# Moving a third of the one-hot row matching from the Vector engine to the Scalar engine in the sorting phase

A Trainium2 kernel in raw Bass, reviewed for correctness before it was run.

## The reference

~~~python
import numpy as np
import jax
import jax.numpy as jnp
def _softmax(x, axis=-1):
    return jax.nn.softmax(x, axis=axis)
def _gelu(x):
    return jax.nn.gelu(x, approximate=True)
def _silu(x):
    return jax.nn.silu(x)
def _sigmoid(x):
    return jax.nn.sigmoid(x)
def _layernorm(x, axis=-1, eps=1e-05):
    m = jnp.mean(x, axis=axis, keepdims=True)
    v = jnp.var(x, axis=axis, keepdims=True)
    return (x - m) / jnp.sqrt(v + eps)
def _scatter_add(tgt, idx, src, axis=0):
    return tgt.at[idx].add(src)
def _segment_sum(src, seg, n):
    return jax.ops.segment_sum(src, seg, n)
kernel_name = 'mk_gps_d1_gnn_r8_4f2f99'
def setup_inputs(seed: int=0):
    np.random.seed(seed)
    _w = jnp.asarray
    def _rec_inputs():
        import jax
        import jax.numpy as jnp
        _gk = jax.random.key(seed)
        x = -0.0002117 + 1 * jax.random.normal(jax.random.fold_in(_gk, 1), (12500, 256), jnp.float32)
        src = jax.random.randint(jax.random.fold_in(_gk, 2), (200000,), 0, 12500, jnp.int32)
        dst = jax.random.randint(jax.random.fold_in(_gk, 3), (200000,), 0, 12500, jnp.int32)
        _o = jnp.argsort(dst, stable=True)
        src = src[_o]
        dst = dst[_o]
        edge_weight = jax.random.uniform(jax.random.fold_in(_gk, 12), (200000,), jnp.float32, 0.0, 1)
        return (x, src, dst, edge_weight)
    x, src, dst, edge_weight = _rec_inputs()
    def _L0_gnn_setup():
        import jax, jax.numpy as jnp
        import numpy as np
        N_NODES = 12500
        N_EDGES = 400000
        IN_F = 256
        OUT_F = 256
        key = jax.random.key(seed)
        k1, k2, k3, k4, k5, k6 = jax.random.split(key, 6)
        H = jax.random.normal(k1, (N_NODES, IN_F), dtype=jnp.float32)
        row = jax.random.randint(k2, (N_EDGES,), 0, N_NODES)
        col = jax.random.randint(k3, (N_EDGES,), 0, N_NODES)
        edge_index = jnp.stack([row, col], axis=0)
        edge_vals = jax.random.uniform(k4, (N_EDGES,), dtype=jnp.float32)
        stdv = 1.0 / np.sqrt(OUT_F)
        W = jax.random.uniform(k5, (IN_F, OUT_F), dtype=jnp.float32, minval=-stdv, maxval=stdv)
        b = jax.random.uniform(k6, (OUT_F,), dtype=jnp.float32, minval=-stdv, maxval=stdv)
        return {'H': H, 'edge_index': edge_index, 'edge_vals': edge_vals, 'W': W, 'b': b}
    _L0_gnn_all = _L0_gnn_setup()
    _L0_gnn_in = {k: v for k, v in _L0_gnn_all.items() if k in ('W', 'b')}
    del _L0_gnn_all
    def _L0_mix_setup():
        import jax, jax.numpy as jnp
        import numpy as np
        NUM_HEADS = 8
        key = jax.random.key(seed)
        ks = jax.random.split(key, 5)
        B, N, C = (8, 2048, 256)
        x = jax.random.normal(ks[0], (B, N, C), dtype=jnp.float32)
        Wq = jax.random.normal(ks[1], (C, C), dtype=jnp.float32) * 0.02
        Wkv = jax.random.normal(ks[2], (2 * C, C), dtype=jnp.float32) * 0.02
        Wproj = jax.random.normal(ks[3], (C, C), dtype=jnp.float32) * 0.02
        bproj = jnp.zeros((C,), dtype=jnp.float32)
        return {'x': x, 'Wq': Wq, 'Wkv': Wkv, 'Wproj': Wproj, 'bproj': bproj}
    _L0_mix_all = _L0_mix_setup()
    _L0_mix_in = {k: v for k, v in _L0_mix_all.items() if k in ('Wq', 'Wkv', 'Wproj', 'bproj')}
    del _L0_mix_all
    def _L0_ffn_setup():
        import jax, jax.numpy as jnp
        import numpy as np
        D_MODEL = 256
        EXPERT_DIM = 512
        NUM_EXPERTS = 8
        TOP_K = 2
        SEQ_LEN = 256
        BATCH = 2
        key = jax.random.key(seed)
        ks = jax.random.split(key, 8)
        s = 0.02
        x = jax.random.normal(ks[0], (SEQ_LEN, BATCH, D_MODEL), dtype=jnp.float32)
        Wg = jax.random.normal(ks[1], (D_MODEL, NUM_EXPERTS), dtype=jnp.float32) * s
        bg = jax.random.normal(ks[2], (NUM_EXPERTS,), dtype=jnp.float32) * s
        bias = jnp.zeros((NUM_EXPERTS,), dtype=jnp.float32)
        W1 = jax.random.normal(ks[3], (NUM_EXPERTS, D_MODEL, EXPERT_DIM), dtype=jnp.float32) * s
        b1 = jax.random.normal(ks[4], (NUM_EXPERTS, EXPERT_DIM), dtype=jnp.float32) * s
        W2 = jax.random.normal(ks[5], (NUM_EXPERTS, EXPERT_DIM, D_MODEL), dtype=jnp.float32) * s
        b2 = jax.random.normal(ks[6], (NUM_EXPERTS, D_MODEL), dtype=jnp.float32) * s
        return {'x': x, 'Wg': Wg, 'bg': bg, 'bias': bias, 'W1': W1, 'b1': b1, 'W2': W2, 'b2': b2}
    _L0_ffn_all = _L0_ffn_setup()
    _L0_ffn_in = {k: v for k, v in _L0_ffn_all.items() if k in ('Wg', 'bg', 'bias', 'W1', 'b1', 'W2', 'b2')}
    del _L0_ffn_all
    return {'x': x, 'src': src, 'dst': dst, 'edge_weight': edge_weight, 'L0_gnn_W': _L0_gnn_in['W'], 'L0_gnn_b': _L0_gnn_in['b'], 'L0_mix_Wq': _L0_mix_in['Wq'], 'L0_mix_Wkv': _L0_mix_in['Wkv'], 'L0_mix_Wproj': _L0_mix_in['Wproj'], 'L0_mix_bproj': _L0_mix_in['bproj'], 'L0_ffn_Wg': _L0_ffn_in['Wg'], 'L0_ffn_bg': _L0_ffn_in['bg'], 'L0_ffn_bias': _L0_ffn_in['bias'], 'L0_ffn_W1': _L0_ffn_in['W1'], 'L0_ffn_b1': _L0_ffn_in['b1'], 'L0_ffn_W2': _L0_ffn_in['W2'], 'L0_ffn_b2': _L0_ffn_in['b2']}
def reference(x, src, dst, edge_weight, L0_gnn_W, L0_gnn_b, L0_mix_Wq, L0_mix_Wkv, L0_mix_Wproj, L0_mix_bproj, L0_ffn_Wg, L0_ffn_bg, L0_ffn_bias, L0_ffn_W1, L0_ffn_b1, L0_ffn_W2, L0_ffn_b2):
    import jax
    import jax.numpy as jnp
    def _L0_gnn_ref(H, edge_index, edge_vals, W, b):
        import jax, jax.numpy as jnp
        import numpy as np
        N_NODES = 12500
        N_EDGES = 400000
        IN_F = 256
        OUT_F = 256
        HW = H @ W
        row, col = (edge_index[0], edge_index[1])
        msgs = edge_vals[:, None] * HW[col]
        AHW = jax.ops.segment_sum(msgs, row, num_segments=N_NODES)
        return AHW + b
    def _L0_mix_ref(x, Wq, Wkv, Wproj, bproj):
        import jax, jax.numpy as jnp
        import numpy as np
        NUM_HEADS = 8
        B, N, C = x.shape
        h = NUM_HEADS
        d = C // h
        q = jnp.einsum('bnc,oc->bno', x, Wq).reshape(B, N, h, d).transpose(0, 2, 1, 3)
        kv = jnp.einsum('bnc,oc->bno', x, Wkv).reshape(B, N, 2, h, d)
        k = kv[:, :, 0].transpose(0, 2, 1, 3)
        v = kv[:, :, 1].transpose(0, 2, 1, 3)
        q = jax.nn.elu(q) + 1.0
        k = jax.nn.elu(k) + 1.0
        k_sum = k.sum(axis=2)
        D_inv = 1.0 / jnp.maximum(jnp.einsum('bhnd,bhd->bhn', q, k_sum), 1e-06)
        context = jnp.einsum('bhnd,bhne->bhde', k, v)
        attn = jnp.einsum('bhnd,bhde->bhne', q, context) * D_inv[..., None]
        out = attn.transpose(0, 2, 1, 3).reshape(B, N, C)
        out = jnp.einsum('bnc,oc->bno', out, Wproj) + bproj
        return out
    def _L0_ffn_ref(x, Wg, bg, bias, W1, b1, W2, b2):
        import jax, jax.numpy as jnp
        import numpy as np
        D_MODEL = 256
        EXPERT_DIM = 512
        NUM_EXPERTS = 8
        TOP_K = 2
        SEQ_LEN = 256
        BATCH = 2
        x_flat = x.reshape(-1, D_MODEL)
        gate_logits = x_flat @ Wg + bg + bias
        topk_vals, topk_idx = jax.lax.top_k(gate_logits, TOP_K)
        topk_w = jax.nn.softmax(topk_vals, axis=-1)
        combine = (jax.nn.one_hot(topk_idx, NUM_EXPERTS, dtype=x.dtype) * topk_w[..., None]).sum(axis=1)
        h = jax.nn.relu(jnp.einsum('td,edh->teh', x_flat, W1) + b1)
        y = jnp.einsum('teh,ehd->ted', h, W2) + b2
        out = jnp.einsum('ted,te->td', y, combine)
        return out.reshape(x.shape)
    edge_index = jnp.stack([src, dst])
    xn = _layernorm(x, axis=-1)
    x = x + _L0_gnn_ref(xn, edge_index, edge_weight, L0_gnn_W, L0_gnn_b) + _L0_mix_ref(xn[None], L0_mix_Wq, L0_mix_Wkv, L0_mix_Wproj, L0_mix_bproj)[0]
    x = x + _L0_ffn_ref(_layernorm(x, axis=-1)[None], L0_ffn_Wg, L0_ffn_bg, L0_ffn_bias, L0_ffn_W1, L0_ffn_b1, L0_ffn_W2, L0_ffn_b2)[0]
    return x
_drawn_inputs = setup_inputs
def setup_inputs(seed=0):
    import zlib
    import numpy as np
    out = dict(_drawn_inputs(seed))
    spreads = {'L0_mix_bproj': (0.0, 0.1), 'L0_ffn_bias': (0.0, 0.288)}
    factors = {'L0_mix_Wq': 8.0,
     'L0_mix_Wkv': 8.0,
     'L0_mix_Wproj': 8.0,
     'L0_ffn_bg': 7.191,
     'L0_ffn_b1': 22.746,
     'L0_ffn_b2': 6.529}
    for name, (base, spread) in spreads.items():
        noise = np.random.default_rng([zlib.crc32(name.encode()), seed]).standard_normal(out[name].shape)
        drawn = base * np.exp(spread * noise) if base else spread * noise
        out[name] = jnp.asarray(drawn.astype(out[name].dtype))
    for name, factor in factors.items():
        out[name] = (out[name] * factor).astype(out[name].dtype)
    return out
~~~

## The kernel before

This version passed the check below.

Parts that the change does not touch are left out, as marked.

~~~python
from contextlib import ExitStack
from concourse.bass import DynSlice
class Steps:
    def __init__(self, eng, sem):
        self.eng, self.sem, self.base, self.count = eng, sem, 0, 0
    def done(self, instruction):
        instruction.then_inc(self.sem, 1)
        self.count += 1
    def settle(self):
        self.eng.wait_ge(self.sem, self.base + self.count)
    def mark(self):
        return self.base + self.count
    def reach(self, mark):
        self.eng.wait_ge(self.sem, mark)
def load_offsets(eng, name, row, first, count, top):
    registers = name if isinstance(name, list) else [eng.alloc_register(f"{name}{i}") for i in range(count)]
    eng.load(registers, row[0:1, first:first + count] if isinstance(first, int) else row[0:1, DynSlice(first, count)])
    return [eng.snap(r, min_val=0, max_val=top) for r in registers]
def gps_layer(nc, x, src, dst, edge_weight, gnn_W, gnn_b, mix_Wq, mix_Wkv, mix_Wproj, mix_bproj,
              ffn_Wg, ffn_bg, ffn_bias, ffn_W1, ffn_b1, ffn_W2, ffn_b2, out):
    import concourse.bass as bass
    from concourse import mybir
    F32, BF16, I32 = mybir.dt.float32, mybir.dt.bfloat16, mybir.dt.int32
    ALU, ACT, AX = mybir.AluOpType, mybir.ActivationFunctionType, mybir.AxisListType.X
    ds = bass.ds
    Offset = bass.IndirectOffsetOnAxis
    P = 128
    N, C = x.shape
    E = src.shape[0]
    KC = C // P
    NB = -(-N // P)
    LAST = N - (NB - 1) * P
    PAIRS = NB // 2
    HEADS, HD = 8, 32
    EXPERTS, _, HID = ffn_W1.shape
    KH = HID // P
    EPS = 1e-5
    NG = -(-E // P)
    GC = 21
    K = -(-NG // GC)
    NGP = K * GC
    SEG = -(-NG // P)
    NCOL = SEG * P
    FULL_SEG = NG // P
    TAIL = NG - FULL_SEG * P
    TAIL_FULL = (E - FULL_SEG * P * P) // P
    TAIL_REST = E - FULL_SEG * P * P - TAIL_FULL * P
    STEP = 3
    M = K // STEP
    GS = STEP * GC
    CG = GC * P
    R = 32
    G8 = 8
    PER = R // G8
    SLOTS = P * R
    PIECES = 4
    PAD = 1 << 14
    assert NB * 2 * (G8 - 1) + CG <= SLOTS and K % STEP == 0 and NCOL >= NGP and M % 5 == 0 and TAIL_REST
    SET, SETS, RING = 4, 4, 8
    TT = -(-((NG * P + NB * (P - 1)) // P) // SET) * SET
    RSEG = -(-TT // P)
    TC = RSEG * P
    LIST = 1 << (TC * P // G8 + SLOTS // G8 - 1).bit_length()
    PART_MAX = 4
    TSETS = TT // SET
    CONTEXT_SETS, MIX_SETS = 3, 5
    CONTEXT_FIRST = RING
    WEIGHT_FIRST = CONTEXT_FIRST + CONTEXT_SETS * PAIRS
    MIX_FIRST = WEIGHT_FIRST + SETS
    MIX_END = MIX_FIRST + MIX_SETS * PAIRS
    AHEAD_SETS, AHEAD_SEG = RING, 3
    EARLY_FILL = 10
    XG = 8
    XGROUPS = -(-NB // XG)
    assert MIX_END < TSETS and TSETS * SET <= TC and 2 * PAIRS == NB and PAIRS % 2 and RING == 2 * SETS
    SP_SPAN, SP_SET = 16, 27
    ACT_SPAN, ACT_SET = 20, 37
    SP_FETCHED = (TSETS - 1 - SP_SET) // SP_SPAN + 1
    ACT_FETCHED = (TSETS - 1 - ACT_SET) // ACT_SPAN + 1
    SP_TILE, ACT_TILE = SP_SET * SET + SET - 1, ACT_SET * SET + SET - 1
# ... lines 81 to 83 left out
    FETCHED = SP_FETCHED + ACT_FETCHED
    TURN = 7
    TB = 2 * TURN
    TURNS = PAIRS // TURN
    CR = C + 4
    BT = C + KH + 4
    UNITS = (2 * N + EXPERTS * (2 * P - 1)) // (2 * P)
    UNIT_FROM = [0] + [t * 4 * TURN * P // (2 * P) - (EXPERTS - 1) for t in range(1, TURNS)] + [UNITS]
    CHUNKS = [[(u, min(u + 4, UNIT_FROM[t + 1])) for u in range(UNIT_FROM[t], UNIT_FROM[t + 1], 4)] for t in range(TURNS)]
    CHUNK_OF = {u: (t, i, u - first) for t in range(TURNS) for i, (first, end) in enumerate(CHUNKS[t]) for u in range(first, end)}
    REGION = -(-(N + 2 * P) // (2 * P))
    BLANK_UNIT = EXPERTS * REGION
    DUMP = (BLANK_UNIT + 1) * 2 * P
    UNIT_RING = 4
    FIRST_PARTS, COUNT_AT = 2, [14, 30]
    ROUTE_FIRST, ROUTE_PACE, STEPS_PER_SLOT = 5, 10, 4
    SENDS = 4 * TURN
    SEND_AT = [None, None, 2] + [ROUTE_FIRST + ROUTE_PACE * (t - 3) + 7 for t in range(3, TURNS)]
    BLANKS_AT = UNIT_FROM[TURNS - 1] - 15
    TABLE_AT = [None, None] + [SEND_AT[t] + 8 for t in range(2, TURNS - 1)] + [SEND_AT[TURNS - 1] + 13]
    assert PAIRS == TURNS * TURN and UNITS <= P and KH == 4 and BLANKS_AT + 11 < UNIT_FROM[TURNS - 1]
    assert all(TABLE_AT[t] < UNIT_FROM[t] and SEND_AT[t] + 14 <= UNIT_FROM[t] + 1 for t in range(2, TURNS))
    assert N % P == LAST and NB % TB == 0 and EXPERTS == 8
    assert KC * HID == KH * C and NB % 4 == 2 and KC == 2 and 4 * C == 1024 and HID == 512
    h_table = nc.dram_tensor("h_table", (NB * P, C), F32, kind="Internal").ap()
    xt_dram = nc.dram_tensor("xt_dram", (PAIRS, P, KC * 2 * P), F32, kind="Internal").ap()
    lists = nc.dram_tensor("lists", (G8 * LIST, G8 * PIECES), BF16, kind="Internal").ap()
    block_dram = nc.dram_tensor("block_dram", (NCOL * P,), BF16, kind="Internal").ap()
    xtile_dram = nc.dram_tensor("xtile_dram", (TURNS, 3, P), I32, kind="Internal").ap()
    x_sorted = nc.dram_tensor("x_sorted", (DUMP + (2 + 2 * EXPERTS) * P, CR), F32, kind="Internal").ap()
    with ExitStack() as whole:
        def sem(name):
            return whole.enter_context(nc.semaphore(name))
        def sb(name, shape, dtype, scope=whole):
            return scope.enter_context(nc.sbuf_tensor(name, shape, dtype))
# ... lines 119 to 145 left out
        dest_i = sb("dest_i", [P, K, PER], I32, sorting)
        dest_f = sb("dest_f", [P, STEP, PER], F32, sorting)
        slot_group = sb("slot_group", [P, STEP, PER], F32, sorting)
        placed = sb("placed", [P, 4, P], BF16, sorting)
        zeros_list = sb("zeros_list", [P, C], F32, sorting)
        tri_f = sb("tri_f", [P, P], F32, sorting)
        diff_f = sb("diff_f", [P, P], F32, sorting)
        ident_s = sb("ident_s", [P, P], BF16, sorting)
        half_mask = sb("half_mask", [P, 2], BF16, sorting)
        iota_b = sb("iota_b", [P, NB], BF16, sorting)
        iota_q = sb("iota_q", [P, P], BF16, sorting)
        row_no = sb("row_no", [P, 1], F32, sorting)
        pos_i = sb("pos_i", [P, 3, GS], I32, sorting)
        pos_f = sb("pos_f", [P, GS], F32, sorting)
        q_pair = sb("q_pair", [P, GS, 2], BF16, sorting)
        r_pair = sb("r_pair", [P, GS, 2], BF16, sorting)
        gnn_w = sb("gnn_w", [P, KC, C], F32, sorting)
        bias_in = sb("bias_in", [P, 2, C], F32, sorting)
        x_buf = sb("x_buf", [P, 14, 2 * C], F32, sorting)
        row_sum = sb("row_sum", [P, NB], F32, sorting)
        row_neg = sb("row_neg", [P, NB], F32, sorting)
        row_sq = sb("row_sq", [P, NB], F32, sorting)
        row_scale = sb("row_scale", [P, NB], F32, sorting)
        row_shift = sb("row_shift", [P, NB], F32, sorting)
        row_tmp = sb("row_tmp", [P, 2, NB], F32, sorting)
# ... lines 171 to 180 left out
        counting.close()
        rows = sb("rows", [P, STEP, 3, CG // 3 + 2], BF16, sorting)
        hot_t = sb("hot_t", [P, STEP, CG], BF16, sorting)
        hot_q = sb("hot_q", [P, STEP, GC, P], BF16, sorting)
        hot_r = sb("hot_r", [P, GS, R], BF16, sorting)
# ... lines 186 to 190 left out
        LENT = NB // 7 - 3
# ... lines 192 to 277 left out
        bank = [whole.enter_context(nc.psum_tensor(f"bank{i}", [P, 512], F32)) for i in range(8)]
# ... lines 279 to 298 left out
        s_block_g = sem("s_block_g")
        s_hots = sem("s_hots")
        s_hots_read = sem("s_hots_read")
        s_counts = sem("s_counts")
        s_rank = sem("s_rank")
        s_words = sem("s_words")
        s_turned = sem("s_turned")
        s_turned_out = sem("s_turned_out")
        s_table_psum = sem("s_table_psum")
        s_tables = sem("s_tables")
        s_rows = [sem(f"s_rows{i}") for i in range(STEP)]
        s_hot_t = sem("s_hot_t")
        s_from_q = sem("s_from_q")
        s_looked = sem("s_looked")
        s_found = sem("s_found")
        s_dest = sem("s_dest")
        s_hot_w = sem("s_hot_w")
        s_placed = sem("s_placed")
        s_placed_out = sem("s_placed_out")
        s_listed = [sem(f"s_listed{i}") for i in range(4)]
        s_late = sem("s_late")
        s_read_back = [sem(f"s_read_back{i}") for i in range(2)]
        s_join_psum = sem("s_join_psum")
        s_joined = sem("s_joined")
        s_back_psum = sem("s_back_psum")
# ... lines 324 to 405 left out
        LISTED = [64 * len(range(i, K, 4)) for i in range(4)]
        PARTS = [(0, 1), (1, 5), (5, 9), (9, RSEG)]
# ... lines 408 to 438 left out
        STORED = [16 * len(range(i, PAIRS, 4)) for i in range(4)]
        N_SOURCE_LOADS, N_EDGE_LOADS = 3, 6
        TURNED = SEG + -(-SEG // 4)
        BANK_BATCHES = 512 // (2 * GS)
        @block.sync
        def _(sp):
# ... lines 445 to 454 left out
            def load_group(j):
                to = x_buf[:, j % 3 * 4:j % 3 * 4 + 4, :]
                if j < XGROUPS - 1:
                    sp.dma_start(to.rearrange("p g (u c) -> p (g u) c", u=2),
                                 x_full[:, XG * j:XG * (j + 1), :]).then_inc(s_x_group[j % 3], 16)
                else:
                    load_last_pair(sp, to[:, 0, :].rearrange("p (u c) -> p u c", u=2), s_x_group[j % 3])
            for j in range(3):
# ... lines 463 to 473 left out
            for h in range(G8):
                wide = lists[h * LIST:h * LIST + TC * P // G8, :].rearrange("(p t) c -> p (t c)", p=P)
                sp.dma_start(wide.rearrange("p (n c) -> p n c", c=2 * C),
                             zeros_list[:, 0:C].bitcast(BF16).unsqueeze(1).to_broadcast([P, TC * PIECES // (2 * C), 2 * C])).then_inc(s_zeroed, 16)
            def bring_rows(c):
                sp.dma_start(rows[0:NB, c % STEP, :, 0:CG // 3],
                             block_dram[c * CG:(c + 1) * CG].rearrange("(n j) -> n j", n=3).partition_broadcast(NB)).then_inc(s_rows[c % STEP], 16)
            sp.wait_ge(s_hots_read, M)
            sp.wait_ge(s_turned, TURNED)
            for c in range(STEP):
                bring_rows(c)
            for c in range(STEP, K):
                sp.wait_ge(s_hot_t, c - STEP + 1)
                bring_rows(c)
            for i in range(4):
                sp.wait_ge(s_listed[i], LISTED[i])
            by_list = lists.rearrange("(h r) c -> h r c", h=G8)
            def bring_list(seg):
                sp.dma_start(read_back[:, seg % 2, :, :],
                             by_list[:, seg * P * P // G8:(seg + 1) * P * P // G8, :].rearrange(
                                 "h (t g) c -> t h (g c)", t=P)).then_inc(s_read_back[seg % 2], 16)
            for slot in range(4):
                sp.wait_ge(s_xt_out[slot], STORED[slot])
                sp.wait_ge(s_h_out[slot], STORED[slot])
            for seg in range(RSEG):
# ... lines 499 to 511 left out
            def bring_x(pair):
                if pair >= 2:
                    sp.wait_ge(s_mix, pair - 1)
                if pair == PAIRS - 1:
                    load_last_pair(sp, x_in[:, pair % 2, :, :], s_x_in[pair % 2])
                else:
                    sp.dma_start(x_in[:, pair % 2, :, :], x_pairs[pair:pair + 1, :, :, :].rearrange("a p u c -> p (a u) c")).then_inc(s_x_in[pair % 2], 16)
            row_registers = [sp.alloc_register(f"row_{i}") for i in range(8)]
# ... lines 520 to 528 left out
            for g in range(PAIRS):
                if g < 2:
                    sp.wait_ge(s_v_psum, PAIRS)
                else:
                    sp.wait_ge(s_q_psum, g - 1)
                bring_xt(g, g % 2)
# ... lines 535 to 538 left out
            def keep(turn):
                first, end = turn * TB, turn * TB + TB
                if turn < TURNS - 1:
                    sp.dma_start(out[first * P:end * P, :].rearrange("(b p) c -> p b c", p=P),
                                 acc[:, first:end, 0:C]).then_inc(s_kept[turn], 16)
                else:
                    sp.dma_start(out[first * P:(NB - 1) * P, :].rearrange("(b p) c -> p b c", p=P),
                                 acc[:, first:NB - 1, 0:C]).then_inc(s_kept[turn], 16)
# ... lines 547 to 593 left out
                    sp.wait_ge(s_marked, u - UNIT_RING + 1)
                sp.dma_start(fx[:, ring, :, :], x_units[ds(units[at], 1), :, :, :].rearrange("a p j c -> p (a j) c")).then_inc(s_fx[ring], 16)
        @block.gpsimd
        def _(pool):
            steps = Steps(pool, s_pool)
            pool.memset(src_i[:, SEG - 1, :], NB * P)
            pool.memset(dst_i[:, SEG - 1, :], 0)
            pool.memset(w_in[:, SEG - 1, :], 0).then_inc(s_const, 1)
            pool.memset(zeros_list[:, :], 0.0).then_inc(s_const, 1)
            pool.iota(iota_b[:, :], [[1, NB]], base=0, channel_multiplier=0, allow_small_or_imprecise_dtypes=True)
            pool.iota(iota_q[:, :], [[1, P]], base=0, channel_multiplier=0, allow_small_or_imprecise_dtypes=True)
            pool.iota(row_no[:, :], [[1, 1]], base=0, channel_multiplier=1, allow_small_or_imprecise_dtypes=True)
            pool.iota(slot_group[:, :, :], [[0, STEP], [1, PER]], base=0, channel_multiplier=PER,
                      allow_small_or_imprecise_dtypes=True)
            steps.done(pool.iota(spill_at[:, :, :], [[0, -(-K // 4)], [SLOTS // G8, 4]], base=TC * P // G8, channel_multiplier=0,
                                 allow_small_or_imprecise_dtypes=True))
            steps.done(pool.memset(is_block[:, :], 1.0))
            pool.memset(eps_col[:, :], EPS)
            pool.memset(counts[:, :, :, :], 0.0)
            steps.done(pool.memset(half_mask[:, :], 1.0))
            steps.done(pool.memset(ones_bf[:, :], 1.0))
            steps.done(pool.memset(ident[:, :], 0.0))
            steps.done(pool.memset(tri_f[:, :], 1.0))
            steps.settle()
            pool.affine_select(out=spill_at[:, :, :], in_=spill_at[:, :, :], pattern=[[0, -(-K // 4)], [0, 4]], compare_op=ALU.is_ge,
                               fill=0.0, base=-NB, channel_multiplier=1)
            pool.affine_select(out=is_block[:, :], in_=is_block[:, :], pattern=[[0, 1]], compare_op=ALU.is_ge,
                               fill=0.0, base=NB - 1, channel_multiplier=-1)
            pool.affine_select(out=half_mask[:, 0:1], in_=half_mask[:, 0:1], pattern=[[0, 1]], compare_op=ALU.is_ge,
                               fill=0.0, base=P // 2 - 1, channel_multiplier=-1)
            pool.affine_select(out=tri[:, :], in_=ones_bf[:, :], pattern=[[1, P]], compare_op=ALU.is_gt,
                               fill=0.0, base=0, channel_multiplier=-1)
            pool.affine_select(out=tri_f[:, :], in_=tri_f[:, :], pattern=[[1, P]], compare_op=ALU.is_gt,
                               fill=0.0, base=0, channel_multiplier=-1)
            steps.done(pool.affine_select(out=ident[:, :], in_=ident[:, :], pattern=[[-1, P]], compare_op=ALU.not_equal,
                                          fill=1.0, base=0, channel_multiplier=1))
            steps.settle()
            pool.tensor_copy(ident_s[:, :], ident[:, :])
            pool.affine_select(out=diff_f[:, :], in_=ident[:, :], pattern=[[-1, P]], compare_op=ALU.not_equal,
                               fill=-1.0, base=1, channel_multiplier=1).then_inc(s_const, 1)
            def pass_gate():
                pool.sem_inc(s_passed, 1)
# ... lines 636 to 651 left out
            pool.wait_ge(s_bias_row, 1)
            pool.iota(iota_tile[:, :], [[1, TC]], base=0, channel_multiplier=0, allow_small_or_imprecise_dtypes=True)
            steps.done(pool.tensor_copy(ident_bf[:, :], ident[:, :]))
            steps.settle()
            pool.engine_nop().then_inc(s_late, 1)
            pool.iota(iota_n[:, :], [[1, P]], base=0, channel_multiplier=0, allow_small_or_imprecise_dtypes=True)
            pool.iota(lane[:, :], [[1, 1]], base=0, channel_multiplier=1, allow_small_or_imprecise_dtypes=True)
            steps.done(pool.memset(head_mask[:, :], 1.0))
            steps.done(pool.memset(row_ok[:, :, :], 1.0))
            steps.settle()
            pool.affine_select(out=row_ok[:, 1, :], in_=row_ok[:, 1, :], pattern=[[0, P]], compare_op=ALU.is_ge,
                               fill=0.0, base=LAST - 1, channel_multiplier=-1)
            heads = head_mask[:, :].rearrange("p (h d) -> p h d", d=HD)
            steps.done(pool.affine_select(out=heads, in_=heads, pattern=[[-HD, P // HD], [0, HD]],
                                          compare_op=ALU.is_ge, fill=0.0, base=0, channel_multiplier=1))
            steps.settle()
            steps.done(pool.affine_select(out=heads, in_=heads, pattern=[[HD, P // HD], [0, HD]],
# ... lines 669 to 687 left out
            pool.iota(iota_x[:, :], [[1, 1]], base=0, channel_multiplier=1,
                      allow_small_or_imprecise_dtypes=True).then_inc(s_const, 1)
            pool.iota(acc[:, :, C:C + 1], [[P, NB], [0, 1]], base=0, channel_multiplier=1, allow_small_or_imprecise_dtypes=True)
            pool.iota(region[:, 0, :], [[REGION * 2 * P, EXPERTS]], base=0, channel_multiplier=0, allow_small_or_imprecise_dtypes=True)
# ... lines 692 to 701 left out
            pool.affine_select(out=last_ok[:, :], in_=last_ok[:, :], pattern=[[0, 1]], compare_op=ALU.is_ge,
                               fill=0.0, base=LAST - 1, channel_multiplier=-1).then_inc(s_const, 1)
            def send(t, i):
                b, k = t * TB + i // 2, i % 2
# ... lines 706 to 728 left out
            for turn in range(TURNS):
                pool.wait_ge(s_kept[turn], 32 if turn == TURNS - 1 else 16)
            waiting = [(t, i) for t in range(FIRST_PARTS, TURNS) for i in range(SENDS)]
            blanks = list(range(2 * EXPERTS))
            for u in range(UNITS):
                if u >= SEND_AT[FIRST_PARTS]:
                    for _ in range(3 - u % 2):
                        if waiting and u >= SEND_AT[waiting[0][0]]:
                            t, i = waiting.pop(0)
                            if i == 0:
# ... lines 739 to 742 left out
                            send(t, i)
                        elif not waiting and blanks and u >= BLANKS_AT:
                            i = blanks.pop(0)
                            if i == 0:
# ... lines 747 to 749 left out
                add_unit(u)
            assert not waiting and not blanks
            pool.wait_ge(s_y_out, 32 * UNITS)
        @block.scalar
        def _(act):
# ... lines 755 to 761 left out
            def row_stats(j):
                first, n = XG * j, min(XG, NB - XG * j)
                act.wait_ge(s_x_group[j % 3], 16 * (j // 3 + 1) if j < XGROUPS - 1 else 16 * (j // 3 + 3))
                rows_of = x_buf[:, j % 3 * 4:j % 3 * 4 + 4, :].rearrange("p g (u c) -> p (g u) c", u=2)
                for i in range(n):
# ... lines 767 to 778 left out
            act.wait_ge(s_x_read, XGROUPS)
            act.activation(row_scale[:, :], row_sq[:, :], ACT.Sqrt, bias=eps_col[:, :], scale=1.0 / C).then_inc(s_std, 1)
            h_pairs = h_table.rearrange("(g u p) c -> g p u c", u=2, p=P)
            def load_pair(g):
# ... lines 783 to 786 left out
                if g < PAIRS - 1:
                    act.dma_start(pair_of(g % 4), x_pairs[g]).then_inc(s_x_pair[g % 4], 16)
                else:
                    load_last_pair(act, pair_of(g % 4), s_x_pair[g % 4])
            def store_xt(g):
# ... lines 792 to 805 left out
            for i in range(TURNED):
                act.wait_ge(s_turned, i + 1)
                ps = bank[7 - 2 * (i % 2)]
                if i < SEG:
                    act.activation(words_bf[:, i * P:(i + 1) * P, :], ps[:, :].rearrange("p (c t) -> p t c", c=PIECES),
                                   ACT.Copy).then_inc(s_turned_out, 1)
                else:
                    a = (i - SEG) * 4 * P
                    n = min(4 * P, NCOL - a)
                    act.activation(rank_g[:, a:a + n], ps[:, 0:n], ACT.Copy, scale=0.5).then_inc(s_turned_out, 1)
            act.wait_ge(s_row_scale, 1)
            def normalise(g):
                act.wait_ge(s_x_pair[g % 4], 16 * (g // 4 + 1) if g < PAIRS - 1 else 16 * (g // 4 + 3))
                if g >= 2:
                    act.wait_ge(s_xt_psum, g - 1)
                for u in range(2):
                    b = 2 * g + u
                    scaled = act.activation(x_buf[:, 4 + g % 2, u * C:(u + 1) * C], x_buf[:, g % 4, u * C:(u + 1) * C], ACT.Identity,
                                            bias=row_shift[:, b:b + 1], scale=row_scale[:, b:b + 1])
                scaled.then_inc(s_xn, 1)
            def copy_xt(g):
# ... lines 827 to 829 left out
                    act.wait_ge(s_xt_out[g % 4], 16 * (g // 4))
                act.activation(x_buf[:, 6 + g % 4, :], bank[5 + g % 2][:, :], ACT.Copy).then_inc(s_xt, 1)
            def copy_h(g):
                act.wait_ge(s_proj, g + 1)
                if g >= 4:
                    act.wait_ge(s_h_out[g % 4], 16 * (g // 4))
                act.activation(x_buf[:, 10 + g % 4, :], bank[g % 2][:, :], ACT.Copy).then_inc(s_h_read, 1)
            def copy_placed(c):
                act.wait_ge(s_placed, c + 1)
                if c >= 4:
                    act.wait_ge(s_listed[c % 4], 64 * (c // 4))
                act.activation(placed[:, c % 4, :], bank[2 + c % 2][:, 0:P], ACT.Copy).then_inc(s_placed_out, 1)
            for m in range(M):
                g = 2 * m
                normalise(g)
                copy_placed(STEP * m)
                if m:
                    store_h(g - 1)
                load_pair(g + 4)
                copy_xt(g)
                if g + 1 < PAIRS:
                    normalise(g + 1)
                copy_placed(STEP * m + 1)
                store_xt(g)
                load_pair(g + 5)
                copy_h(g)
                if g + 1 < PAIRS:
                    copy_xt(g + 1)
                copy_placed(STEP * m + 2)
# ... lines 859 to 866 left out
            act.wait_ge(s_hot_w, K)
            act.wait_ge(s_looked, M)
            act.wait_ge(s_found, M)
            for piece in range(EARLY_FILL):
# ... lines 871 to 897 left out
            def split_k(unit, first=False):
# ... lines 899 to 901 left out
                act.activation(exp_kq[:, :], bank[4][:, :], ACT.Exp)
                act.activation(relu_kq[:, :], bank[4][:, :], ACT.Relu).then_inc(s_k_split, 1)
                act.wait_ge(s_v_psum, unit + 1)
                if not first:
                    act.wait_ge(s_ctx, unit)
                made = bank[5][:, :].rearrange("p (u h c) -> p u h c", u=2, h=KC)
                if first:
                    act.activation(v_sb[:, 0, :, 0:P], made[:, 0, :, :], ACT.Copy)
                    act.activation(v_sb[:, 1, :, 0:P], made[:, 1, :, :], ACT.Identity, scale=row_ok[:, 1, 0:1]).then_inc(s_v, 1)
                else:
                    act.activation(v_sb[:, :, :, 0:P], made, ACT.Copy).then_inc(s_v, 1)
# ... lines 913 to 922 left out
            def split_q(g, first=False):
# ... lines 924 to 928 left out
                act.activation(exp_kq[:, :], bank[4][:, :], ACT.Exp)
                act.activation(relu_kq[:, :], bank[4][:, :], ACT.Relu).then_inc(s_q_split, 1)
            for g in range(PAIRS):
                split_q(g, first=g == 0)
                fetch_ahead(MIX_FIRST + g * MIX_SETS, MIX_FIRST + (g + 1) * MIX_SETS)
            fetch_ahead(MIX_END, CONTEXT_FIRST + ACT_FETCHED * ACT_SPAN)
            def root(turn):
                act.wait_ge(s_var, turn + 1)
                act.activation(rstd[:, turn * TB:turn * TB + TB], row_mean[:, turn * TB:turn * TB + TB, 1], ACT.Sqrt,
                               bias=eps_col[:, :]).then_inc(s_std, 1)
            def copy_logits(g):
                act.wait_ge(s_logit_psum, g + 1)
# ... lines 941 to 946 left out
            def normalise(g):
                if g % TURN == 0:
                    turn = g // TURN
                    act.wait_ge(s_scaled, turn + 1)
                    act.wait_ge(s_kept[turn], 32 if turn == TURNS - 1 else 16)
                for b in (2 * g, 2 * g + 1):
                    last = act.activation(acc[:, b, 0:C], acc[:, b, 0:C], ACT.Identity, bias=mean_shift[:, b:b + 1], scale=rstd[:, b:b + 1])
# ... lines 954 to 987 left out
            for u in range(UNITS):
# ... lines 989 to 997 left out
                copy_x(u, u % 2)
                if u % ROUTE_PACE == (ROUTE_FIRST + 5) % ROUTE_PACE and ROUTE_FIRST < u and 3 + (u - ROUTE_FIRST) // ROUTE_PACE < TURNS:
                    softmax_exp(3 + (u - ROUTE_FIRST) // ROUTE_PACE)
        @block.tensor
        def _(pe):
# ... lines 1003 to 1024 left out
            for i in range(TURNED):
# ... lines 1026 to 1030 left out
                if i < SEG:
                    for c in range(PIECES):
                        piece = word[:, c // 2, i, :].bitcast(BF16).rearrange("p (j c) -> p j c", c=2)[:, :, c % 2]
                        last = nc.tensor.matmul(ps[:, c * P:(c + 1) * P], piece, ident_s[:, :], start=True, stop=True)
                else:
                    if i == SEG:
                        pe.wait_ge(s_rank, 1)
# ... lines 1038 to 1045 left out
            nc.tensor.matmul(bank[0][:, 0:1], tri_f[:, :], tiles_f[:, 0:1], start=True, stop=True).then_inc(s_table_psum, 1)
            pe.wait_ge(s_tables, 2)
            nc.tensor.matmul(bank[1][:, 0:K], tri_f[:, :], run_f[:, 4, :], start=True, stop=True).then_inc(s_table_psum, 1)
            pe.wait_ge(s_tables, 3)
            nc.tensor.matmul(bank[2][:, 0:K], diff_f[:, :], run_f[:, 7, :], start=True, stop=True).then_inc(s_table_psum, 1)
            def look(m):
                if m:
                    pe.wait_ge(s_found, m)
                nc.tensor.matmul(bank[4][:, 0:4 * GS].rearrange("p (g c) -> p g c", c=4), ident_s[:, :],
                                 rank_g[:, m * GS:(m + 1) * GS].unsqueeze(2).to_broadcast([P, GS, 4]),
                                 start=True, stop=True, skip_group_check=True)
                for c in range(STEP):
                    pe.wait_ge(s_hot_t, m * STEP + c + 1)
                    for g in range(GC):
                        at = 4 * (c * GC + g)
                        nc.tensor.matmul(bank[4][:, at:at + 4], hot_t[0:NB, c, g * P:(g + 1) * P],
                                         place_bf[0:NB, m * STEP + c, g, :, :].rearrange("p h c -> p (h c)"),
                                         start=False, stop=True, skip_group_check=True)
                pe.wait_ge(s_from_q, m + 1)
                for i in range(STEP * PER):
                    c, u = i // PER, i % PER
                    at = C + 3 * i
                    nc.tensor.matmul(bank[4][:, at:at + 3], from_q[:, i, 2:P + 2], jump_bf[:, m * STEP + c, 0:3],
                                     start=True, stop=False, skip_group_check=True)
                    next_run = from_q[:, i - 1, 2:P + 2] if u else from_q[:, i + PER - 1, 1:P + 1]
                    last = nc.tensor.matmul(bank[4][:, at + 2:at + 3], next_run, jump_bf[:, m * STEP + c, 3:4],
                                            start=False, stop=True, skip_group_check=True)
                last.then_inc(s_looked, 1)
            def place(c):
                pe.wait_ge(s_hot_w, c + 1)
# ... lines 1076 to 1233 left out
            def mix_unit(g):
                first, half = g == 0, g % 2
                for slot in aggregate_sets(MIX_FIRST + g * MIX_SETS, MIX_SETS):
# ... lines 1237 to 1258 left out
                    elif slot == MIX_SETS - 1:
                        pe.wait_ge(s_qn, g + 1)
                        if not first:
                            pe.wait_ge(s_mix_added, g)
                        pe.wait_ge(s_x_in[half], g // 2 * 16 + (48 if g == PAIRS - 1 else 16))
                        for u in range(2):
                            nc.tensor.matmul(bank[6][:, u * C:(u + 1) * C], ident[:, :], x_in[:, half, u, :], start=True, stop=False)
# ... lines 1266 to 1380 left out
        def _(dve):
            steps = Steps(dve, s_dve)
            V = nc.vector
# ... lines 1384 to 1395 left out
            def ranks_and_words():
                H = P // 2
# ... lines 1398 to 1544 left out
            def find_rows(c):
                dve.wait_ge(s_rows[c % STEP], 16 * (c // STEP + 1))
                V.tensor_scalar(hot_t[0:NB, c % STEP, :].rearrange("p (n j) -> p n j", n=3), rows[0:NB, c % STEP, :, 0:CG // 3], row_no[0:NB, :], None,
                                ALU.is_equal).then_inc(s_hot_t, 1)
            def find_third(c, n):
                if n == 0:
                    dve.wait_ge(s_rows[c % STEP], 16 * (c // STEP + 1))
                made = V.tensor_scalar(hot_t[0:NB, c % STEP, n * CG // 3:(n + 1) * CG // 3], rows[0:NB, c % STEP, n, 0:CG // 3], row_no[0:NB, :], None,
                                       ALU.is_equal)
                if n == 2:
                    made.then_inc(s_hot_t, 1)
            def find_runs(m):
                n = STEP * PER
# ... lines 1558 to 1560 left out
            def found_step(m, ahead):
                dve.wait_ge(s_looked, m + 1)
                look = bank[4][:, 0:4 * GS].rearrange("p (g h c) -> p g h c", h=2, c=2)
                jump = bank[4][:, C:C + 3 * STEP * PER].rearrange("p (k i c) -> p k i c", k=STEP, c=3)
# ... lines 1565 to 1587 left out
            WORD_STEPS = (512 - P) // (2 * GS)
# ... lines 1589 to 1593 left out
            def hot_words(c, hot_r_made, between):
# ... lines 1595 to 1598 left out
                steps.done(V.tensor_tensor(hot_q[:, i, :, :].rearrange("p g (n u) -> p g n u", u=2),
                                           (pairs_psum if i == 1 else pairs_q).to_broadcast([P, GC, P // 2, 2]),
                                           q_pair[:, mine, :].unsqueeze(2).to_broadcast([P, GC, P // 2, 2]), ALU.is_equal))
                between(2 * i + 1)
                if i == 0:
                    steps.reach(hot_r_made)
                at = c // STEP % WORD_STEPS * GS + i * GC
                words = bank[7][:, 2 * at:2 * (at + GC)].rearrange("p (g w) -> p g w", w=2)
                V.tensor_tensor(hot_w[:, i, :, :, :], hot_r[:, mine, :].unsqueeze(3).to_broadcast([P, GC, R, 2]),
                                words.unsqueeze(2).to_broadcast([P, GC, R, 2]), ALU.mult).then_inc(s_hot_w, 1)
            dve.wait_ge(s_turned_out, TURNED)
            steps.done(V.memset(from_q[:, :, 0:2], 0.0))
            steps.done(V.tensor_copy(iota_psum, iota_q[:, :]))
            for c in range(STEP):
                find_rows(c)
            steps.settle()
            find_runs(0)
            for m in range(M):
                found_step(m, m + 1 < M)
                steps.done(V.tensor_tensor(hot_r[:, :, :].rearrange("p g (n u) -> p g n u", u=2),
                                           pairs_q[:, :, 0:R // 2, :].to_broadcast([P, GS, R // 2, 2]),
                                           r_pair[:, :, :].unsqueeze(2).to_broadcast([P, GS, R // 2, 2]), ALU.is_equal))
                if m % WORD_STEPS == 0:
                    bring_words(m)
                made = steps.mark()
                def between(i):
                    if m + 1 < M:
                        find_third(m * STEP + STEP + 1 + i // 3, i % 3)
                for c in range(STEP):
                    between(2 * c)
                    hot_words(m * STEP + c, made, between)
            dve.wait_ge(s_late, 1)
            V.tensor_scalar(past_tile[:, :], iota_tile[:, :], tiles_f[:, 2:3], None, ALU.is_ge).then_inc(s_past, 1)
            def select_tile(k, j):
                return V.tensor_scalar(select[:, k % 2, j, :], iota_n[:, :], records[:, k * SET + j, 1:2].bitcast(F32),
                                       records[:, k * SET + j, 2:3].bitcast(F32), ALU.is_equal, ALU.mult)
            block_registers = [dve.alloc_register(f"block{j}") for j in range(SET)]
            def add_tile(k, j, blocks):
                to = acc_flat[:, ds(blocks[j], C)]
                ps = bank[k % 2 * 2 + j // 2][:, (j % 2) * C:(j % 2 + 1) * C]
# ... lines 1639 to 2041 left out
            PLACED = 12
# ... lines 2043 to 2131 left out
_INS = ["x", "src", "dst", "edge_weight", "L0_gnn_W", "L0_gnn_b", "L0_mix_Wq", "L0_mix_Wkv", "L0_mix_Wproj",
        "L0_mix_bproj", "L0_ffn_Wg", "L0_ffn_bg", "L0_ffn_bias", "L0_ffn_W1", "L0_ffn_b1", "L0_ffn_W2", "L0_ffn_b2"]
def kernel(**inputs):
# ... lines 2135 to 2140 left out
    for name in _INS:
        a = np.ascontiguousarray(inputs[name])
        arrays[f"in_{name}"] = a
        args.append(nc.dram_tensor(f"in_{name}", a.shape, mybir.dt.from_np(a.dtype), kind="ExternalInput").ap())
    out = nc.dram_tensor("out", inputs["x"].shape, mybir.dt.float32, kind="ExternalOutput").ap()
# ... lines 2146 to 2148 left out
~~~

## The change

The Vector engine builds the one-hot `hot_t` for all three batches of a sorting step. This version gives the third batch of each step to the Scalar engine, which forms the same 0/1 mask as `Relu(1 - (row - p)^2)` in two activations. The Sync and Tensor engines wait on a new semaphore, `s_hot_act`, for that batch, and `s_hot_t` now counts two batches per step. The aim is to take work off the busy Vector engine and put it into slack on the Scalar engine.

~~~diff
--- before.py
+++ after.py
@@ -154,8 +154,10 @@
         half_mask = sb("half_mask", [P, 2], BF16, sorting)
         iota_b = sb("iota_b", [P, NB], BF16, sorting)
         iota_q = sb("iota_q", [P, P], BF16, sorting)
         row_no = sb("row_no", [P, 1], F32, sorting)
+        row_back = sb("row_back", [P, 1], F32, sorting)
+        one_col = sb("one_col", [P, 1], F32, sorting)
         pos_i = sb("pos_i", [P, 3, GS], I32, sorting)
         pos_f = sb("pos_f", [P, GS], F32, sorting)
         q_pair = sb("q_pair", [P, GS, 2], BF16, sorting)
         r_pair = sb("r_pair", [P, GS, 2], BF16, sorting)
@@ -307,8 +309,9 @@
         s_table_psum = sem("s_table_psum")
         s_tables = sem("s_tables")
         s_rows = [sem(f"s_rows{i}") for i in range(STEP)]
         s_hot_t = sem("s_hot_t")
+        s_hot_act = sem("s_hot_act")
         s_from_q = sem("s_from_q")
         s_looked = sem("s_looked")
         s_found = sem("s_found")
         s_dest = sem("s_dest")
@@ -482,9 +485,12 @@
             sp.wait_ge(s_turned, TURNED)
             for c in range(STEP):
                 bring_rows(c)
             for c in range(STEP, K):
-                sp.wait_ge(s_hot_t, c - STEP + 1)
+                if c % STEP == STEP - 1:
+                    sp.wait_ge(s_hot_act, c // STEP)
+                else:
+                    sp.wait_ge(s_hot_t, (c // STEP - 1) * (STEP - 1) + c % STEP + 1)
                 bring_rows(c)
             for i in range(4):
                 sp.wait_ge(s_listed[i], LISTED[i])
             by_list = lists.rearrange("(h r) c -> h r c", h=G8)
@@ -602,8 +608,10 @@
             pool.memset(zeros_list[:, :], 0.0).then_inc(s_const, 1)
             pool.iota(iota_b[:, :], [[1, NB]], base=0, channel_multiplier=0, allow_small_or_imprecise_dtypes=True)
             pool.iota(iota_q[:, :], [[1, P]], base=0, channel_multiplier=0, allow_small_or_imprecise_dtypes=True)
             pool.iota(row_no[:, :], [[1, 1]], base=0, channel_multiplier=1, allow_small_or_imprecise_dtypes=True)
+            pool.iota(row_back[:, :], [[1, 1]], base=0, channel_multiplier=-1, allow_small_or_imprecise_dtypes=True)
+            pool.memset(one_col[:, :], 1.0)
             pool.iota(slot_group[:, :, :], [[0, STEP], [1, PER]], base=0, channel_multiplier=PER,
                       allow_small_or_imprecise_dtypes=True)
             steps.done(pool.iota(spill_at[:, :, :], [[0, -(-K // 4)], [SLOTS // G8, 4]], base=TC * P // G8, channel_multiplier=0,
                                  allow_small_or_imprecise_dtypes=True))
@@ -838,12 +846,28 @@
                 act.wait_ge(s_placed, c + 1)
                 if c >= 4:
                     act.wait_ge(s_listed[c % 4], 64 * (c // 4))
                 act.activation(placed[:, c % 4, :], bank[2 + c % 2][:, 0:P], ACT.Copy).then_inc(s_placed_out, 1)
+            def far_rows(m):
+                c = m * STEP + STEP - 1
+                act.wait_ge(s_rows[c % STEP], 16 * (m + 1))
+                if m:
+                    act.wait_ge(s_looked, m)
+                act.activation(hot_t[0:NB, STEP - 1, :].rearrange("p (n j) -> p n j", n=3), rows[0:NB, STEP - 1, :, 0:CG // 3],
+                               ACT.Square, bias=row_back[0:NB, :])
+            def match_rows():
+                act.activation(hot_t[0:NB, STEP - 1, :], hot_t[0:NB, STEP - 1, :], ACT.Relu, bias=one_col[0:NB, :],
+                               scale=-1.0).then_inc(s_hot_act, 1)
+            far_rows(0)
+            match_rows()
             for m in range(M):
                 g = 2 * m
+                if m + 1 < M:
+                    far_rows(m + 1)
                 normalise(g)
                 copy_placed(STEP * m)
+                if m + 1 < M:
+                    match_rows()
                 if m:
                     store_h(g - 1)
                 load_pair(g + 4)
                 copy_xt(g)
@@ -1054,9 +1078,12 @@
                 nc.tensor.matmul(bank[4][:, 0:4 * GS].rearrange("p (g c) -> p g c", c=4), ident_s[:, :],
                                  rank_g[:, m * GS:(m + 1) * GS].unsqueeze(2).to_broadcast([P, GS, 4]),
                                  start=True, stop=True, skip_group_check=True)
                 for c in range(STEP):
-                    pe.wait_ge(s_hot_t, m * STEP + c + 1)
+                    if c == STEP - 1:
+                        pe.wait_ge(s_hot_act, m + 1)
+                    else:
+                        pe.wait_ge(s_hot_t, m * (STEP - 1) + c + 1)
                     for g in range(GC):
                         at = 4 * (c * GC + g)
                         nc.tensor.matmul(bank[4][:, at:at + 4], hot_t[0:NB, c, g * P:(g + 1) * P],
                                          place_bf[0:NB, m * STEP + c, g, :, :].rearrange("p h c -> p (h c)"),
@@ -1608,9 +1635,9 @@
                                 words.unsqueeze(2).to_broadcast([P, GC, R, 2]), ALU.mult).then_inc(s_hot_w, 1)
             dve.wait_ge(s_turned_out, TURNED)
             steps.done(V.memset(from_q[:, :, 0:2], 0.0))
             steps.done(V.tensor_copy(iota_psum, iota_q[:, :]))
-            for c in range(STEP):
+            for c in range(STEP - 1):
                 find_rows(c)
             steps.settle()
             find_runs(0)
             for m in range(M):
@@ -1621,10 +1648,10 @@
                 if m % WORD_STEPS == 0:
                     bring_words(m)
                 made = steps.mark()
                 def between(i):
-                    if m + 1 < M:
-                        find_third(m * STEP + STEP + 1 + i // 3, i % 3)
+                    if m + 1 < M and i % 2 == 0:
+                        find_third(m * STEP + STEP + 1, i // 2)
                 for c in range(STEP):
                     between(2 * c)
                     hot_words(m * STEP + c, made, between)
             dve.wait_ge(s_late, 1)
~~~

## The check

The check is the build for the chip, then a run in the instruction-level simulator with its race detector on. The run must end, and the outputs must be finite and agree with the reference within bounds. The ways it can end:

A. it passes
B. a data race: two accesses to the same memory (SBUF, PSUM or DRAM) that nothing orders, a PSUM bank conflict among them
C. a semaphore race: a wait that different increments can meet, or an increment or clear that is not ordered with a wait and can change what the wait sees
D. deadlock or hang: instructions wait on each other for ever, whether the build finds the cycle, the simulator stops, or the run times out
E. NaN or inf turns up in an output or on the way
F. wrong values: finite, but they differ from the reference by more than the check allows
G. a read of memory that was never written or still holds another tile's data, or an access out of bounds
H. the build refuses the kernel: no space, an operand or instruction that the hardware rules do not allow, or a check of the builder such as low-precision accumulation
I. the chip stops the program with an error

## The review, before the run

Sizes: N=12500 gives NB=98. E=200000 gives NG=1563, K=75, M=25, STEP=3, GC=21 and CG=2688.

**1. `hot_t` slot 2, between the two activations (least trusted).** `far_rows` writes `hot_t[0:NB, STEP - 1, :]` with `ACT.Square`. `match_rows` then reads the same bytes with `ACT.Relu` and writes them in place. `far_rows` carries no `then_inc`, and `match_rows` has no wait.

- Before the loop, `far_rows(0)` and `match_rows()` stand back to back.
- Inside the loop, `normalise(g)` and `copy_placed(STEP * m)` lie between them. Their waits are on `s_x_pair`, `s_xt_psum` (for g-1), `s_placed` and, from c = 4 on, `s_listed`. None of these follows from completion of the `far_rows` just issued.

So the read-after-write rests on program order alone. The Trainium skill's VectorE page says program order does not make a same-engine read-after-write safe, and it names a ScalarE case measured stale.

This file treats the hazard as real elsewhere. Pool calls `steps.settle()` between a memset and the `affine_select` that reads it. The Vector engine calls `steps.reach(hot_r_made)` before reading `hot_r`. The new pair has no counterpart, so a race detector that asks for completion would report it on the first pair.

**2. `hot_t` storage reused from the counting scope.** `hot_t` is allocated after `counting.close()`, so it can overlay counting buffers. Its first writer used to be the Vector engine, after all of that engine's table work. Now ACT writes slot 2 once `s_rows[2]` reaches 16. That follows `s_hots_read` and `s_turned`, but not the `s_tables` work. If a table-phase temporary lies under slot 2, this is a second unordered pair. The hidden allocations leave this open.

**3. Counts.**
- `s_hot_t`: two before the loop, then two per step. PE waits for `m * (STEP - 1) + c + 1`, which is 2m+1 and 2m+2. This relies on the hidden part of `found_step` still making slot 0 of the next step. The old `between`, which started at `m * STEP + STEP + 1`, implies that it does.
- `between` on even i gives 0, 2, 4, so thirds 0, 1, 2 of batch 3m+4. All three are made and the last one increments.
- `s_hot_act`: one before the loop plus 24 inside it makes 25. PE's last wait is 25. SP's last wait, at c=74, is 24.
- SP reuse of `rows`: slot 2 of step m waits for m matches. Slots 0 and 1 wait for 2(m-1)+1 and 2(m-1)+2. Each covers the previous reader of that slot.

**4. Slot 2 against PE.** `far_rows(m+1)` waits for `s_looked` ≥ m+1, so `look(m)` has finished reading. `look(m+1)` waits for `s_hot_act` ≥ m+2. Safe.

**5. Deadlock.** `far_rows(m+1)` waits for `look(m)` and stands ahead of `normalise(2m)`. `match_rows` stands behind `copy_placed(3m)`. PE must therefore issue `look(m)` before the transposes of pair 2m, and `look(m+1)` after `place(3m)`. The PE loop is hidden. An order that looks one step ahead late in the trip satisfies both. The SP chain has no cycle: batch 3m+5 needs only match m and step m's Vector batches.

**6. Numerics.** Row numbers and the pad 98 are exact in bf16. A difference of 0 gives 1, ±1 gives exactly 0, and larger differences go negative and clamp to 0. Rounding 98² to bf16 cannot change that. `row_back` is -p.

**7. Constants and space.** `row_back` and `one_col` are written on Pool before `eps_col`, which ACT already uses earlier, so the same ordering covers them. The additions are two [P, 1] tensors and one semaphore. Shapes [98, 3, 896] match on both sides.

Chances: A 0.24, B 0.63, C 0.01, D 0.07, E 0.01, F 0.02, G 0.01, H 0.01, I 0.00.

Forecast: B

## The result

The version failed with a data race.

~~~text
RaceCondition: Single-core race (core 0)
READ(hot_t) without proper synchronization with prior op WRITE(hot_t) which is Activation instruction #243, but this READ is only synchronized with Activation instructions through #240.
Prior Instruction I-33666 : ACT Activation wait:S[s_rows2]>=16 out=[dt.bfloat16@hot_t_set+5376:[[8064, 98], [1, 2688]]] in=[dt.bfloat16@rows_set+5388:[[8082, 98], [898, 3], [1, 896]], dt.float32@row_back_set:[[1, 98], [1, 1]], 1, 0] func=ActivationFunctionType.Square 
Current Instruction I-33667 : ACT Activation out=[dt.bfloat16@hot_t_set+5376:[[8064, 98], [1, 2688]]] in=[dt.bfloat16@hot_t_set+5376:[[8064, 98], [1, 2688]], dt.float32@one_col_set:[[1, 98], [1, 1]], -1, 0] func=ActivationFunctionType.Relu  update:S[s_hot_act]++1
~~~

## The repair

A later version passed the same check. Against the failing version:

~~~diff
--- before.py
+++ after.py
@@ -846,40 +846,43 @@
                 act.wait_ge(s_placed, c + 1)
                 if c >= 4:
                     act.wait_ge(s_listed[c % 4], 64 * (c // 4))
                 act.activation(placed[:, c % 4, :], bank[2 + c % 2][:, 0:P], ACT.Copy).then_inc(s_placed_out, 1)
             def far_rows(m):
                 c = m * STEP + STEP - 1
                 act.wait_ge(s_rows[c % STEP], 16 * (m + 1))
                 if m:
                     act.wait_ge(s_looked, m)
-                act.activation(hot_t[0:NB, STEP - 1, :].rearrange("p (n j) -> p n j", n=3), rows[0:NB, STEP - 1, :, 0:CG // 3],
-                               ACT.Square, bias=row_back[0:NB, :])
+                steps.done(act.activation(hot_t[0:NB, STEP - 1, :].rearrange("p (n j) -> p n j", n=3), rows[0:NB, STEP - 1, :, 0:CG // 3],
+                                          ACT.Square, bias=row_back[0:NB, :]))
             def match_rows():
+                steps.settle()
                 act.activation(hot_t[0:NB, STEP - 1, :], hot_t[0:NB, STEP - 1, :], ACT.Relu, bias=one_col[0:NB, :],
                                scale=-1.0).then_inc(s_hot_act, 1)
             far_rows(0)
             match_rows()
+            far_rows(1)
+            match_rows()
             for m in range(M):
                 g = 2 * m
-                if m + 1 < M:
-                    far_rows(m + 1)
                 normalise(g)
                 copy_placed(STEP * m)
-                if m + 1 < M:
-                    match_rows()
+                if m + 2 < M:
+                    far_rows(m + 2)
                 if m:
                     store_h(g - 1)
                 load_pair(g + 4)
                 copy_xt(g)
                 if g + 1 < PAIRS:
                     normalise(g + 1)
                 copy_placed(STEP * m + 1)
+                if m + 2 < M:
+                    match_rows()
                 store_xt(g)
                 load_pair(g + 5)
                 copy_h(g)
                 if g + 1 < PAIRS:
                     copy_xt(g + 1)
                 copy_placed(STEP * m + 2)
                 store_h(g)
                 if g + 1 < PAIRS:
                     store_xt(g + 1)
~~~

## Which parts matter

Each of these was run through the same check:

- only the part of the repair at lines 855 to 858 (from `act.activation(hot_t[0:NB, STEP - 1, :].rearrange("p (n j) -> p n j", `) of the failing version: deadlocked ("DeadlockException: Deadlock detected! / simulate(): machine quiescent with 54 timeline(s) still parked — deadlock: /   core 0 I-118: parked on SemWait { wait: SyncWait { sync_type: semaphore, id: 139, ant_name: Some("s_hot_act"), wait_mode: sem_ge_imm, wait_value: Some(2), wait_reg: None }, receive_overhead_ns: 0 }")
- only the part of the repair at lines 862 to 869 (from `for m in range(M):`) of the failing version: failed with a data race, as before
- only the part of the repair at lines 877 to 877 (from `store_xt(g)`) of the failing version: failed with a data race, as before
- the repair without its part at lines 855 to 858 (from `act.activation(hot_t[0:NB, STEP - 1, :].rearrange("p (n j) -> p n j", `) of the failing version: failed with a data race, as before
- the repair without its part at lines 862 to 869 (from `for m in range(M):`) of the failing version: deadlocked ("DeadlockException: Deadlock detected! / simulate(): machine quiescent with 54 timeline(s) still parked — deadlock: /   core 0 I-118: parked on SemWait { wait: SyncWait { sync_type: semaphore, id: 139, ant_name: Some("s_hot_act"), wait_mode: sem_ge_imm, wait_value: Some(2), wait_reg: None }, receive_overhead_ns: 0 }")
- the repair without its part at lines 877 to 877 (from `store_xt(g)`) of the failing version: deadlocked ("DeadlockException: Deadlock detected! / simulate(): machine quiescent with 53 timeline(s) still parked — deadlock: /   core 0 I-124: parked on SemWait { wait: SyncWait { sync_type: semaphore, id: 139, ant_name: Some("s_hot_act"), wait_mode: sem_ge_imm, wait_value: Some(3), wait_reg: None }, receive_overhead_ns: 0 }")

## Why

**The fault.** The Scalar engine builds batch 2 of a step in two activations over the same bytes. `far_rows` writes `hot_t[0:NB, STEP - 1, :]` with `ACT.Square`. `match_rows` then reads that slice and overwrites it with `ACT.Relu`. The Square increments no semaphore and the Relu waits on none, so only program order links them.

**How the message arises.** I-33666 is the Square waiting for `s_rows2` >= 16. `far_rows(m)` waits for `16 * (m + 1)`, so this is `far_rows(0)`, placed before the loop. I-33667 is the Relu of the `match_rows()` on the next line. Its only semaphore action is `update:S[s_hot_act]++1`. Both name `hot_t_set+5376`, which is slot 2 (2 × 2688). The checker had ACT synchronised through Activation #240, while the write is #243, so it reported the read. The run stopped at this first pair. Whether the pairs inside the loop, with `normalise` and `copy_placed` between them, would be reported was not run.

**What cures it.** The part at lines 855 to 858 wraps the Square in `steps.done(...)` and starts `match_rows` with `steps.settle()`. The Square now increments a semaphore on completion, and ACT waits for that count before the Relu. This is real ordering and does not just silence the check. Leaving this part out brings the race back. Either of the other two parts alone leaves the race as it was.

**What else the repair removes.** With only that part applied, the run deadlocks at `s_hot_act` >= 2, so the version held a second fault behind the race. The parked instruction shown is most likely SP's wait. SP waits for `c // STEP`, which is 2 at c=8 and 3 at c=11. Those are three trips apart at one wait and one DMA each, which matches I-118 and I-124.

At that point `s_hot_act` is 1, from the match before the loop. SP has passed c=7, which needs `s_hot_t` >= 4. The fourth increment comes from batch 4, which the Vector engine makes after `found_step(0)`, and that waits for `s_looked` >= 1. So `far_rows(1)` had its rows and its look. What remains in front of the second match on ACT is `normalise(0)` and `copy_placed(0)`.

The likely cycle, in code order:
- On ACT, `copy_placed(0)` stands before the second `match_rows()`, and waits for `place(0)`.
- On PE, `look(1)` would stand before `place(0)`, and waits for `s_hot_act` >= 2.

PE's main loop is left out above, so its half of the cycle is inferred.

**The other two parts.** Lines 862 to 869 put `far_rows(1)` and a match before the loop, and `far_rows(m + 2)` after `copy_placed(STEP * m)`. The count is then 2 before any `copy_placed`. Without this part the run still parks at 2.

Line 877 supplies the match of each trip with `m + 2 < M`, after `copy_placed(STEP * m + 1)`. Without it the count stays at 2 and the run parks at 3. With everything in place there are 2 + 23 = 25 matches, as before. These two parts cure the deadlock and do nothing for the reported race.

**Not settled.** Which semaphore had carried ACT to #240, and the exact PE order.

## On a chip

The Trainium skill's VectorE page says program order does not make a same-engine read-after-write safe, and reports stale reads on VectorE and for a ScalarE accumulator result used as the next operation's scale. It does not measure this shape, where the Relu streams the 2688 columns from the start and reaches the freshest ones last, so whether stale values would appear is not shown. The wait cycle behind the race rests on semaphore waits and on each engine's instruction order, so it should hang a chip too (not run).

## The review in hindsight

The forecast was right, and for the right reason. The deciding step was "`far_rows` carries no `then_inc`, and `match_rows` has no wait", followed by the comparison with `steps.settle()` on Pool and `steps.reach(hot_r_made)` on the Vector engine. It also placed the report at the first pair, before the loop, which is where the tool raised it.

The storage-reuse suspicion in point 2 is closed by the passing repair. That version still has ACT write slot 2 in `far_rows(0)` before the loop, and no race is reported there.

Point 5 worked out the right condition: PE must issue "`look(m+1)` after `place(3m)`". It then named an order that would be safe, for a loop that is left out: "An order that looks one step ahead late in the trip satisfies both." The run with only the ordering part deadlocks at `s_hot_act` >= 2, so PE's order is apparently not that one. The lines that would settle PE's order are not printed; the review said so and kept 0.07 on D, so this is no reading error. It did not affect the letter, because the race is met first.

## What to carry to other kernels

When one operation is split into two on the same engine, with the second reading what the first wrote, give the first a completion increment and the second a wait on it. Program order alone is not enough, even when the two instructions are adjacent.

When work moves to another engine's in-order queue, list every wait that now stands in front of the new increment and compare it with where the consumer waits for that increment. A race reported first can hide a wait cycle, so trace the waits again after ordering the pair.
